# A change to a kernel

A Trainium2 kernel in raw Bass. Each change is traced through the code before it is run; then its result is given, and at the end why.

## The inputs

From the reference program:

~~~python
kernel_name = 'mk_decoder_preln_d2_seqx_r4_e1f229'
~~~

The reference program's inputs, by name, type and shape:

~~~text
x: float32 [8, 512, 256]
ctx_1024: float32 [8, 64, 256]
mask_Bx1xSxS2_bk1: bool [8, 1, 512, 64]
L0_attn_w_q: float32 [256, 1024]
L0_attn_w_k: float32 [256, 1024]
L0_attn_w_v: float32 [256, 1024]
L0_attn_w_proj: float32 [1024, 256]
L0_attn_b_proj: float32 [256]
L0_attn_ln_gamma: float32 [256]
L0_attn_ln_beta: float32 [256]
L0_xattn_Wq: float32 [256, 256]
L0_xattn_bq: float32 [256]
L0_xattn_Wk: float32 [256, 256]
L0_xattn_bk: float32 [256]
L0_xattn_Wv: float32 [256, 256]
L0_xattn_bv: float32 [256]
L0_ffn_W1: float32 [8, 1024, 256]
L0_ffn_b1: float32 [8, 1024]
L0_ffn_W2: float32 [8, 256, 1024]
L0_ffn_b2: float32 [8, 256]
L1_attn_gate_norm_w: float32 [256]
L1_attn_gate_in_norm_w: float32 [256]
L1_attn_gate_w: float32 [8, 256]
L1_attn_gp_norm_w: float32 [8, 256]
L1_attn_gp_w: float32 [8, 1024, 256]
L1_attn_dp_norm_w: float32 [8, 512]
L1_attn_dp_w: float32 [8, 256, 512]
L1_xattn_Wq: float32 [256, 256]
L1_xattn_bq: float32 [256]
L1_xattn_Wk: float32 [256, 256]
L1_xattn_bk: float32 [256]
L1_xattn_Wv: float32 [256, 256]
L1_xattn_bv: float32 [256]
L1_xattn_Wo: float32 [256, 256]
L1_xattn_bo: float32 [256]
L1_ffn_w1: float32 [1024, 256]
L1_ffn_b1: float32 [1024]
L1_ffn_w2: float32 [256, 1024]
L1_ffn_b2: float32 [256]
~~~

## The kernel

This version passes the check below. Parts that the changes do not touch are left out, as marked.

~~~python
from contextlib import ExitStack
import numpy as np
import concourse.bass as bass
from concourse import mybir
F32 = mybir.dt.float32
F16 = mybir.dt.float16
BF16 = mybir.dt.bfloat16
I32 = mybir.dt.int32
U32 = mybir.dt.uint32
U8 = mybir.dt.uint8
ALU = mybir.AluOpType
ACT = mybir.ActivationFunctionType
AX = mybir.AxisListType
# ... lines 14 to 16 left out
P = 128
B, S, D = 8, 512, 256
TT = S // P
NT = B * TT
DC = D // P
SK = 64
ROUND = 1.5 * 2.0 ** 23
# ... lines 24 to 27 left out
        self.X = self.sb("X", [P, NT + TT, D], F32)
# ... lines 29 to 33 left out
    def sb(self, name, shape, dt, ctx=None):
        return (ctx or self.ctx).enter_context(self.nc.sbuf_tensor(name, shape, dt))
    def sem(self, name, ctx=None):
        return (ctx or self.ctx).enter_context(self.nc.semaphore(name))
# ... lines 38 to 43 left out
def row_of(vector):
    return vector.partition_broadcast(P)
class LayerNorm:
    def __init__(self, core, ctx, tag, eps, tiles=TT):
        self.core, self.eps = core, eps
# ... lines 49 to 78 left out
    for _ in steps:
# ... lines 80 to 95 left out
        self.core, self.n = core, n
# ... lines 97 to 122 left out
def load_block(core, x):
    nc = core.nc
    with ExitStack() as ctx:
# ... lines 126 to 128 left out
        with nc.Block() as block:
            @block.sync
            def _(sp):
                sp.dma_start(core.X[:, 0:TT, :], x[0].rearrange("(t p) d -> p t d", p=P)).then_inc(loaded, 16)
                sp.wait_ge(loaded, 16)
            @block.vector
            def _(dve):
                nc.vector.memset(core.X[:, NT:NT + TT, :], 0.0)
                nc.vector.memset(core.ones_row[:], 1.0)
                dve.wait_ge(made, 1)
                nc.vector.tensor_copy(core.ident16[:], core.ident[:])
            @block.gpsimd
            def _(pool):
                nc.gpsimd.memset(core.ident[:], 0.0).then_inc(blank, 1)
                pool.wait_ge(blank, 1)
                nc.gpsimd.affine_select(out=core.ident[:], in_=core.ident[:], compare_op=ALU.not_equal, fill=1.0,
                                        base=0, pattern=[[-1, P]], channel_multiplier=1).then_inc(made, 1)
def self_attention(core, x, w_q, w_k, w_v, w_proj, b_proj, gamma, beta):
    nc, X, ps, ident = core.nc, core.X, core.ps, core.ident
# ... lines 148 to 156 left out
    with ExitStack() as ctx:
        sb = lambda name, shape, dt=F32: core.sb(f"a_{name}", shape, dt, ctx)
        sem = lambda name: core.sem(f"a_{name}", ctx)
        lasting = lambda name: core.sem(f"a_{name}")
# ... lines 161 to 163 left out
        peak, peak_all = sb("peak", [P, 3]), sb("peak_all", [P, 3])
        power, up, down = sb("power", [P, 3], I32), sb("up", [P, 3], I32), sb("down", [P, 3], I32)
# ... lines 166 to 220 left out
        in_order = []
# ... lines 222 to 228 left out
        bank_of = {job: n % 2 for n, job in enumerate(in_order)}
        st_bank = lambda n: ST + (1 if n == H * KT - 1 else n % 3)
        st_free = {H * KT - 1: 2, 1: 2}
        with nc.Block() as block:
            @block.sync
            def _(sp):
# ... lines 235 to 271 left out
            def _(pe):
                def take(bank):
                    pe.wait_ge(job_free[bank], 1)
                    pe.sem_inc(job_free[bank], -1)
# ... lines 276 to 312 left out
                def rows(c, pair):
                    s = c % 2
                    if pair == 0:
                        pe.wait_ge(qd_loaded[s], 16 * 2)
                        pe.sem_inc(qd_loaded[s], -(16 * 2))
                    pe.wait_ge(row_taken, 1)
                    pe.sem_inc(row_taken, -1)
                    for j in (2 * pair, 2 * pair + 1):
                        last = nc.tensor.matmul(ps[:, ROW + j % 2, :], qd[:, s, j, :], qk[:, s, K_HI, :], start=True, stop=True)
                    last.then_inc(row_full, 1)
# ... lines 323 to 436 left out
            def _(act):
# ... lines 438 to 529 left out
            def _(dve):
# ... lines 531 to 734 left out
            def _(pool):
                each = lambda vec: vec[:].unsqueeze(1).broadcast_to([P, TT // 2, D])
                halves = (slice(0, TT // 2), slice(TT // 2, TT))
                def base(half):
# ... lines 739 to 743 left out
                    tiles = halves[half]
# ... lines 745 to 817 left out
class LookAhead:
    def __init__(self, core, ctx, tag, bank):
        self.core, self.bank = core, bank
# ... lines 821 to 826 left out
    def rows(self, dve, b):
        ln, X = self.ln, self.core.X
        ln.statistics(dve, lambda t: X[:, b * TT + t, :])
        ln.inverse_root(dve)
        self.normalise(dve, b)
# ... lines 832 to 845 left out
    def turn_chunk(self, c, bank=None):
        nc, ps, bank = self.core.nc, self.core.ps, self.bank if bank is None else bank
# ... lines 848 to 854 left out
    def chunk_out(self, act, c, bank=None):
        act.wait_ge(self.turned, 1)
        act.sem_inc(self.turned, -1)
        self.core.nc.scalar.activation(self.xnT[:, c, :], self.core.ps[:, self.bank if bank is None else bank, :],
# ... lines 859 to 865 stand in the diff
        self.core, self.slot, self.share = core, routes.slot, routes.share
        sb = lambda name, shape, dt=F32: core.sb(f"gate_{name}", shape, dt, ctx)
        sem = lambda name: core.sem(f"gate_{name}", ctx)
        E, K, T = self.E, self.K, self.ROOM_T
        self.ROOM = min(int(512 * 1.5), NT * P // E)
        self.ROWS = E * self.ROOM
        assert K == routes.K and self.ROWS == routes.ROWS
        self.outbox = routes.outbox
        self.inbox = core.nc.dram_tensor("expert_in", (self.ROWS, D), F32, kind="Internal").ap()
        self.u = sb("u", [P, NT, D])
        self.logits = sb("logits", [P, NT, E])
        self.probs, self.hot, self.before = (sb(n, [P, T, E]) for n in ("probs", "hot", "before"))
# ... lines 878 to 887 left out
        self.zeroed, self.sent = core.sem("gate_zeroed"), core.sem("gate_sent")
        self.every = lambda x: x.unsqueeze(2).broadcast_to([P, x.shape[1], E])
        self.each = lambda x, n: x.unsqueeze(1).broadcast_to([P, n, E])
    def tiles(self, h):
# ... lines 892 to 915 left out
    def less_maximum(self, dve, h):
        nc, logits, top = self.core.nc, self.logits[:, self.tiles(h), :], self.top[:, 0:self.TILES[h]]
        dve.drain()
        nc.vector.tensor_reduce(top, logits, AX.X, ALU.max)
        dve.drain()
        nc.vector.tensor_tensor(logits, logits, self.every(top), ALU.subtract).then_inc(self.less_top, 1)
    def power(self, act, h):
        act.wait_ge(self.less_top, 1)
        act.sem_inc(self.less_top, -1)
        self.core.nc.scalar.activation(self.probs[:, 0:self.TILES[h], :], self.logits[:, self.tiles(h), :], ACT.Exp).then_inc(self.powers, 1)
    def choose(self, dve, h):
# ... lines 927 to 954 left out
    def count(self, pe, h, bank):
        nc, ps, N = self.core.nc, self.core.ps, self.TILES[h] * self.E
        kept = self.kept16[:, 0:self.TILES[h], :].rearrange("p t e -> p (t e)")
        nc.tensor.matmul(ps[:, bank, 0:N], self.upto[:], kept, start=True, stop=True)
        nc.tensor.matmul(ps[:, bank, N:2 * N], self.all16[:], kept, start=True, stop=True).then_inc(self.counts_full, 1)
    def slots(self, dve, h, bank, bank_free=None):
        nc, ps, E, n = self.core.nc, self.core.ps, self.E, self.TILES[h]
        N = n * E
        place, before, hot, sums = (x[:, 0:n] for x in (self.place, self.before, self.hot, self.sums))
# ... lines 964 to 974 left out
        last = nc.vector.tensor_tensor(place, before, upto_count, ALU.add)
# ... lines 976 to 995 left out
    def send(self, pool, h):
        pool.wait_ge(self.slots_made, 1)
        pool.sem_inc(self.slots_made, -1)
        tiles = self.tiles(h)
        for t in range(tiles.start, tiles.stop):
            for i in range(self.K):
                self.core.nc.gpsimd.indirect_dma_start(
                    out=self.inbox, out_offset=bass.IndirectOffsetOnAxis(ap=self.slot[:, i, t:t + 1], axis=0),
                    in_=self.u[:, t, :], in_offset=None, bounds_check=self.ROWS - 1, oob_is_err=False).then_inc(self.sent, 16)
def middle(core, gate, context, w_q, b_q, w_k, b_k, w_v, b_v, w_1, b_1, w_2, b_2, gate_norm, gate_in_norm, gate_w):
    nc, X, ps, ident, ident16 = core.nc, core.X, core.ps, core.ident, core.ident16
# ... lines 1007 to 1009 left out
    FC = F // P
    BANKS, EARLY = 8, 6
# ... lines 1012 to 1018 stand in the diff
        sbf = lambda name, shape, dt=F32: core.sb(f"f_{name}", shape, dt, ctx)
        sem = lambda name: core.sem(f"c_{name}", ctx)
        lasting = lambda name: core.sem(f"c_{name}")
        ln = LayerNorm(core, ctx, "c_ln", 1e-5, NT)
        shift = sb("shift", [P, NT])
        xn, xnT = sb("xn", [P, TT, D]), sb("xnT", [P, DC, S])
        w = sb("w", [P, 3, DC, D])
        peak, step, per_step = (sb(n, [P, 3]) for n in ("peak", "step", "per_step"))
# ... lines 1027 to 1066 left out
        v_ready, squared, per_made, u_made, zeros_made = (semg(n) for n in ("v_ready", "squared", "per_made", "u_made", "zeros_made"))
        r_made, r_turned, r_out, gates_full = (semg(n) for n in ("r_made", "r_turned", "r_out", "gates_full"))
# ... lines 1069 to 1072 left out
        free = [sem(f"free{i}") for i in range(BANKS)]
# ... lines 1074 to 1086 left out
        in_order = []
        for b in range(B + GATE_STEPS):
            if b < B:
                in_order += [("pT", b), ("w2T", b, 0), ("w2T", b, 1)]
            if 1 <= b <= B:
                in_order += [("f_rows", b - 1, 0), ("f_rows", b - 1, 1)]
            if b + 1 < B:
                in_order += [("scores", b + 1)]
            if b < B:
                in_order += [("w2T", b, 2), ("w2T", b, 3), ("av", b, 0), ("av", b, 1)]
            if 0 <= b - GATES < B:
# ... lines 1098 to 1105 stand in the diff
                in_order += [("back", b - 1, 0), ("back", b - 1, 1)]
            if b < B:
                in_order += [("pair", b, 1)]
            if b + 2 < B:
                in_order += [("rows", b + 2, 0), ("rows", b + 2, 1)]
            if b < B:
                in_order += [("wT", b)]
            if 0 <= b - QUANTISE < B:
                in_order += [("gate_rows", b - QUANTISE)]
        bank_of = {job: n % BANKS for n, job in enumerate(in_order)}
        with nc.Block() as block:
            @block.sync
            def _(sp):
# ... lines 1119 to 1121 left out
                for dst, src in ((bq_col, b_q), (bk_col, b_k)):
                    for c in range(DC):
                        sp.dma_start(dst[:, c:c + 1], src[c * P:(c + 1) * P].unsqueeze(1)).then_inc(loaded, 16)
                sp.dma_start(bv_row[:], row_of(b_v)).then_inc(loaded, 16)
                sp.dma_start(gw[:], gate_w).then_inc(gate_loaded, 16)
                sp.dma_start(norm1[:], row_of(gate_norm)).then_inc(gate_loaded, 16)
                sp.dma_start(norm2[:], row_of(gate_in_norm)).then_inc(gate_loaded, 16)
# ... lines 1129 to 1150 left out
            def _(pool):
                gate.masks(pool)
                nc.gpsimd.memset(outT[:].rearrange("p c s -> p (c s)"), 0.0).then_inc(zeros_made, 1)
                pool.wait_ge(cols_out, 1)
                pool.sem_inc(cols_out, -1)
                for b in range(B):
                    if b >= 2:
                        pool.wait_ge(b1_used, 1)
                        pool.sem_inc(b1_used, -1)
                    nc.gpsimd.tensor_copy(w1[:, b % 2, :, D:D + 1], b1_col[:, b * FC:(b + 1) * FC].unsqueeze(2)).then_inc(b1_set, 1)
                pool.wait_ge(b1_used, 2)
                pool.sem_inc(b1_used, -2)
                pool.wait_ge(gate.zeroed, 16 * (E + 1))
                pool.wait_ge(u_made, gate.SEQUENCES[0])
                gate.send(pool, 0)
                pool.wait_ge(u_made, B)
                pool.sem_inc(u_made, -B)
            @block.tensor
            def _(pe):
                def take(bank):
                    pe.wait_ge(free[bank], 1)
                    pe.sem_inc(free[bank], -1)
# ... lines 1173 to 1176 left out
                def rows(b, c, bank):
                    if c == 0:
                        pe.wait_ge(rows_made, 1)
                        pe.sem_inc(rows_made, -1)
                    take(bank)
                    turn_rows(lambda t: xn[:, t, c * P:(c + 1) * P], bank, rows_turned)
# ... lines 1183 to 1231 left out
                def pair(g, m):
# ... lines 1233 to 1369 left out
                for b in range(B + GATE_STEPS):
# ... lines 1371 to 1384 left out
                    if 0 <= b - GATES < B:
                        gates(b - GATES)
# ... lines 1387 to 1397 stand in the diff
                        turn_back(b - 1, 0)
                        turn_back(b - 1, 1)
                    if b < B:
                        pair(b, 1)
# ... lines 1402 to 1411 left out
            def _(act):
                def early_out(dst, src, job, column=None):
                    act.wait_ge(pre_full, 1)
                    act.sem_inc(pre_full, -1)
                    if column is None:
                        nc.scalar.activation(dst, src, ACT.Copy).then_inc(free[early_bank[job]], 1)
                    else:
                        nc.scalar.activation(dst, src, ACT.Identity, bias=column).then_inc(free[early_bank[job]], 1)
# ... lines 1420 to 1432 left out
                def rows_turned_out(c, bank):
                    act.wait_ge(rows_turned, 1)
                    act.sem_inc(rows_turned, -1)
                    nc.scalar.activation(xnT[:, c, :], ps[:, bank, :], ACT.Copy).then_inc(free[bank], 1)
                    act.drain().then_inc(rows_out, 1)
                def f_rows_out(b, c):
# ... lines 1439 to 1441 left out
                    nc.scalar.activation(f_xnT[:, c, :], ps[:, bank, :], ACT.Copy).then_inc(free[bank], 1)
# ... lines 1443 to 1451 left out
                def weights_out(b):
# ... lines 1453 to 1455 left out
                    nc.scalar.activation(probsT[:], ps[0:SK, bank, :], ACT.Copy).then_inc(free[bank], 1)
                    act.drain().then_inc(pT_out, 1)
                def w2_out(g, i):
# ... lines 1459 to 1461 left out
                    nc.scalar.activation(w2T[:, 2 * i:2 * i + 2, :].rearrange("p c h -> p (c h)"), ps[:, bank, :],
                                         ACT.Copy).then_inc(free[bank], 1)
                    act.drain().then_inc(w2T_out, 1)
                def pair_turned(g, m):
# ... lines 1466 to 1469 left out
                    nc.scalar.activation(bias[:, g % 2, m:m + 1], ps[:, bank, D:D + 1], ACT.Identity,
                                         bias=b2_col[:, g * DC + m:g * DC + m + 1]).then_inc(free[bank], 1)
# ... lines 1472 to 1499 left out
                def quantise(b):
                    act.wait_ge(per_made, 1)
                    act.sem_inc(per_made, -1)
# ... lines 1503 to 1508 left out
                    act.drain().then_inc(r_made, 1)
                    act.drain().then_inc(a_used, 1)
                def gate_rows_out(b):
# ... lines 1512 to 1514 left out
                    nc.scalar.activation(g_rT[:].rearrange("p t c q -> p (t c q)"), ps16(bank), ACT.Copy).then_inc(free[bank], 1)
# ... lines 1516 to 1523 left out
                nc.scalar.activation(b2_col[:], ps[:, cols, B * FC:B * (FC + DC)], ACT.Copy).then_inc(free[cols], 1)
# ... lines 1525 to 1541 left out
                for b in range(B + GATE_STEPS):
# ... lines 1543 to 1571 left out
                    if b + 2 < B:
                        for c in range(DC):
                            rows_turned_out(c, bank_of["rows", b + 2, c])
                    if b < B:
                        f_normalise(b)
                        wT_turned(b)
                    if b + 3 < B:
# ... lines 1579 to 1587 stand in the diff
                def statistics(b):
                    for n in range(b * TT, (b + 1) * TT):
                        nc.vector.bn_stats(ln.stats[:, n, :], X[:, n, :])
                def less_maximum(bank):
                    dve.wait_ge(sc_full, 1)
                    dve.sem_inc(sc_full, -1)
                    rows = ps[:, bank, 0:TT * SK].rearrange("p (t k) -> p t k", k=SK)
                    nc.vector.tensor_reduce(top[:], rows, AX.X, ALU.max)
                    dve.drain()
                    nc.vector.tensor_tensor(probs[:], rows, top[:].unsqueeze(2).broadcast_to([P, TT, SK]),
                                            ALU.subtract).then_inc(free[bank], 1)
                    dve.drain().then_inc(less_top, 1)
# ... lines 1600 to 1676 left out
                def add_values(b):
# ... lines 1678 to 1681 left out
                    for i in range(2):
# ... lines 1683 to 1690 left out
                        last.then_inc(free[bank], 1)
# ... lines 1692 to 1698 left out
                def add_outputs(b):
                    for i in range(2):
# ... lines 1701 to 1704 left out
                        nc.vector.tensor_tensor(seq, ps[:, bank, :].rearrange("p (j d) -> p j d", d=D), seq,
                                                ALU.add).then_inc(free[bank], 1)
# ... lines 1707 to 1720 left out
                nc.vector.tensor_reduce(gw_sum[0:E, :], gw[:], AX.X, ALU.add, apply_absolute_value=True).then_inc(gw_part, 1)
# ... lines 1722 to 1737 left out
                nc.vector.tensor_scalar(gw_mean[:], ps[:, early_bank["gw"], 0:1], 1.0 / (E * D), 1e-5, ALU.mult, ALU.max).then_inc(free[early_bank["gw"]], 1)
# ... lines 1739 to 1756 left out
                for i in range(B // 2):
# ... lines 1758 to 1760 left out
                    nc.vector.tensor_tensor(v[:, 2 * i:2 * i + 2, :], ps[0:SK, bank, :].rearrange("p (j d) -> p j d", d=D),
                                            bv_row[0:SK, :].unsqueeze(1).broadcast_to([SK, 2, D]), ALU.add).then_inc(free[bank], 1)
# ... lines 1763 to 1765 left out
                nc.vector.tensor_copy(gwT[:].rearrange("p c e -> p (c e)"), ps[:, early_bank["gwT"], 0:DC * E]).then_inc(free[early_bank["gwT"]], 1)
                gate.numbers(dve)
                less_maximum(early_bank["scores0"])
                for b in range(B + GATE_STEPS):
                    if b + 1 < B:
                        less_maximum(bank_of["scores", b + 1])
# ... lines 1772 to 1793 stand in the diff
    nc.vector.tensor_reduce(peak, rows, AX.X, ALU.max, apply_absolute_value=True)
    dve.drain()
    nc.vector.tensor_scalar(peak, peak, 1e-5, None, ALU.max)
    dve.drain()
    nc.vector.reciprocal(per_step, peak)
    nc.vector.tensor_scalar(step, peak, 1.0 / 127.0, None, ALU.mult)
    dve.drain()
    nc.vector.tensor_scalar(per_step, per_step, 127.0, None, ALU.mult)
    dve.drain()
    for t in range(TT):
        part, factor = scale_tile(t)
        nc.vector.tensor_scalar(part, part, factor, ROUND, ALU.mult, ALU.add)
    dve.drain()
class Routes:
    def __init__(self, core, ctx):
        self.core = core
        self.K = 2
        self.ROWS = NT * P
        self.outbox = core.nc.dram_tensor("expert_out", (self.ROWS + 1, D), F32, kind="Internal").ap()
        self.slot = core.sb("m_slot", [P, self.K, NT + 2 * TT], U32, ctx)
        self.share = core.sb("m_share", [P, self.K, NT + 2 * TT], F32, ctx)
    def prepare(self, ctx):
        self.got = self.core.sb("b_got", [P, self.K, TT, D], F32, ctx)
        self.slot_now = self.core.sb("b_slot_now", [P, self.K, TT], U32, ctx)
        self.fetched = [[self.core.sem(f"b_fetched{i}{t}") for t in range(TT)] for i in range(self.K)]
        self.used = self.core.sem("b_used", ctx)
    def choose(self, pool, b, first=False):
        if not first:
            pool.wait_ge(self.used, self.K * TT)
            pool.sem_inc(self.used, -(self.K * TT))
        self.core.nc.gpsimd.tensor_copy(self.slot_now[:], self.slot[:, :, bass.ds(b * TT, TT)])
        pool.drain()
# ... lines 1826 to 1832 left out
    def add(self, dve, b, choices=range(2)):
# ... lines 1834 to 1845 left out
def experts(core, routes, gate, up_norm, up_w, down_norm, down_w):
    nc, X, ps, ident, ident16 = core.nc, core.X, core.ps, core.ident, core.ident16
    E, I, K = 8, 512, 2
    ROOM = min(int(I * 1.5), NT * P // E)
    ROWS = E * ROOM
    assert ROOM == gate.ROOM
    inbox, outbox = gate.inbox, gate.outbox
    RT = ROOM // P
    assert RT == TT
    O = 2 * I
    OC, IC = O // P, I // P
    ps16 = lambda i: ps[:, i, :].bitcast(BF16)
    with ExitStack() as outer:
# ... lines 1859 to 1864 stand in the diff
            lasting = lambda name: core.sem(f"g_{name}")
            junk = sb("junk", [P, OC * D], BF16)
            BUFFERS = 4
            AHEAD = BUFFERS - 1
            W_UP, W_ALL = OC * D, OC * D + DC * I
            stage = [sb(f"stage{j}", [P, W_ALL]) for j in range(BUFFERS)]
            up = [w[:, 0:W_UP].rearrange("p (c h) -> p c h", h=D) for w in stage]
            down = [w[:, W_UP:W_ALL].rearrange("p (c i) -> p c i", i=I) for w in stage]
            below, w3 = sb("below", [P, W_ALL], BF16), sb("w3", [P, W_ALL], BF16)
            w_sum, half_w, minus_half_w = sb("w_sum", [P, BUFFERS, 2]), sb("half_w", [P, 2]), sb("minus_half_w", [P, 2])
            ones = sb("ones", [P, P])
# ... lines 1876 to 1882 stand in the diff
                    for e in range(E):
                        j = e % BUFFERS
                        if e >= BUFFERS:
                            sp.wait_ge(w_used, 1)
# ... lines 1887 to 1897 stand in the diff
                    gate.power(act, REST)
                    def magnitudes(e):
# ... lines 1900 to 1907 left out
                    def turned_out(e):
                        for i in range(3):
# ... lines 1910 to 1912 left out
                            nc.scalar.activation(dst, ps16(TURNED + i), ACT.Copy).then_inc(w_out, 1)
# ... lines 1914 to 1920 left out
                def _(pe):
# ... lines 1922 to 1954 left out
                def _(dve):
# ... lines 1956 to 1984 left out
                    dve.sem_inc(w3_used, -1)
        with ExitStack() as ctx:
# ... lines 1987 to 2006 stand in the diff
            g_full, y_full, gated_made, h_made = (sem(n) for n in ("g_full", "y_full", "gated_made", "h_made"))
            r2_made, r2_turned, r2_out = sem("r2_made"), sem("r2_turned"), sem("r2_out")
            c_full, c_made, c_stored = (sem(n) for n in ("c_full", "c_made", "c_stored"))
            R2T, RIN, G = 0, 3, 4
# ... lines 2011 to 2044 stand in the diff
                        act.wait_ge(ready, 1)
                        act.sem_inc(ready, -1)
                        nc.scalar.activation(out.rearrange("p t n -> p (t n)"), rows.rearrange("p t n -> p (t n)"), ACT.Identity,
                                             bias=minus_round[:]).then_inc(done, 1)
                    def rows_turned_out():
                        act.wait_ge(r_turned, 1)
                        act.sem_inc(r_turned, -1)
                        nc.scalar.activation(rT[:].rearrange("p t c q -> p (t c q)"), ps16(RIN), ACT.Copy).then_inc(r_out, 1)
                    def gate(j, t):
                        act.wait_ge(g_full, 1)
                        act.sem_inc(g_full, -1)
                        nc.scalar.activation(gated[:, t % 2, :], ps[:, G + 2 * (t % 2), :], ACT.Silu,
                                             scale=step[:, j, t:t + 1]).then_inc(gated_made, 1)
# ... lines 2058 to 2077 left out
                    def expert(j, last, first=False):
# ... lines 2079 to 2084 left out
                        for t in (2, 3):
                            gate(j, t)
# ... lines 2087 to 2093 stand in the diff
                            rows_turned_out()
                            gate((j + 1) % 2, 0)
                            gate((j + 1) % 2, 1)
# ... lines 2097 to 2103 stand in the diff
                    expert(0, last=False, first=True)
                    with act.Fori(0, E // 2 - 2) as pair:
# ... lines 2106 to 2116 left out
                def _(pe):
                    def turn_rows():
                        pe.wait_ge(r_made, 1)
                        pe.sem_inc(r_made, -1)
# ... lines 2121 to 2176 left out
                @block.vector
                def _(dve):
# ... lines 2179 to 2193 stand in the diff
                        dve.wait_ge(y_full, 1)
# ... lines 2195 to 2207 stand in the diff
                        nc.vector.tensor_scalar(value[:], h_squares[:], 1.0 / I, 1e-8, ALU.mult, ALU.add)
                        dve.drain()
                        rsqrt(nc, dve, rstd[:], value[:], half[:], tmp[:])
                        nc.vector.tensor_tensor(h_peak[:], h_peak[:], rstd[:], ALU.mult)
                        dve.drain()
                        nc.vector.tensor_scalar(h_peak[:], h_peak[:], 1e-5, None, ALU.max)
                        dve.drain()
                        nc.vector.reciprocal(per_step[:], h_peak[:])
                        nc.vector.tensor_scalar(h_step[:, j], h_peak[:], 1.0 / 127.0, None, ALU.mult)
                        dve.drain()
                        nc.vector.scalar_tensor_tensor(out=per_step[:], in0=per_step[:], scalar=127.0, in1=rstd[:], op0=ALU.mult, op1=ALU.mult)
                        nc.vector.tensor_scalar(h_step[:, j], h_step[:, j], mean_of(e, 1), None, ALU.mult)
                        dve.drain()
                        for t in range(RT):
# ... lines 2222 to 2239 stand in the diff
                        for j in range(2):
                            expert(pair * 2 + j, j, last=False)
                    expert(E - 2, 0, last=False)
                    expert(E - 1, 1, last=True)
def masked_attention(core, routes, next_weights, context, mask, w_q, b_q, w_k, b_k, w_v, b_v, w_o, b_o):
    nc, X, ps, ident = core.nc, core.X, core.ps, core.ident
# ... lines 2246 to 2251 left out
    with ExitStack() as ctx:
        sb = lambda name, shape, dt=F32: core.sb(f"x_{name}", shape, dt, ctx)
        sem = lambda name: core.sem(f"x_{name}", ctx)
        lasting = lambda name: core.sem(f"x_{name}")
# ... lines 2256 to 2273 left out
        kv_loaded, loaded, made = lasting("kv_loaded"), lasting("loaded"), sem("made")
# ... lines 2275 to 2286 left out
        with nc.Block() as block:
            @block.sync
            def _(sp):
                def load_w(i, done):
                    sp.dma_start(w[:, i], (w_q, w_k, w_v, w_o)[i].rearrange("(c p) n -> p c n", p=P)).then_inc(done, 16)
                def load_column(dst, src, done):
                    for c in range(DC):
                        sp.dma_start(dst[:, c:c + 1], src[c * P:(c + 1) * P].unsqueeze(1)).then_inc(done, 16)
                sp.dma_start(c_rows[:], context.rearrange("b s d -> (b s) d").rearrange("(t p) d -> p t d", p=P)).then_inc(kv_loaded, 16)
                load_w(1, kv_loaded)
                load_column(bk_col, b_k, kv_loaded)
                load_w(2, kv_loaded)
                sp.dma_start(bv_row[:], row_of(b_v)).then_inc(kv_loaded, 16)
                load_w(0, loaded)
                load_column(bq_col, b_q, loaded)
                load_w(3, loaded)
                sp.dma_start(bo_row[:], row_of(b_o)).then_inc(loaded, 16)
                sp.dma_start(mask8[:], mask.rearrange("b o s k -> (b o s) k").rearrange("(t p) k -> p t k", p=P)).then_inc(loaded, 16)
                next_weights.load(sp)
                sp.wait_ge(kv_loaded, 16 * KV_LOADS)
                sp.wait_ge(loaded, 16 * LOADS)
            @block.gpsimd
            def _(pool):
# ... lines 2310 to 2328 left out
                def less_maximum(t):
                    pool.wait_ge(top_made, 1)
                    pool.sem_inc(top_made, -1)
                    nc.gpsimd.tensor_tensor(s[:, t % 2], s[:, t % 2], top[:, t % 2].unsqueeze(2).broadcast_to([P, H, SK]),
                                            ALU.subtract).then_inc(less_top, 1)
# ... lines 2334 to 2352 left out
            def _(pe):
# ... lines 2354 to 2469 left out
            def _(act):
# ... lines 2471 to 2483 left out
                def power(t):
                    act.wait_ge(less_top, 1)
                    act.sem_inc(less_top, -1)
                    flat = s[:, t % 2].rearrange("p h k -> p (h k)")
                    nc.scalar.activation(flat, flat, ACT.Exp).then_inc(powers, 1)
# ... lines 2489 to 2538 left out
            def _(dve):
# ... lines 2540 to 2633 left out
class PairWeights:
    F = 1024
    FC = F // P
# ... lines 2637 to 2642 left out
    def load(self, sp):
        w_1, b_1, w_2, b_2 = self.src
        sp.dma_start(self.w1[:], w_1.rearrange("(c p) h -> p c h", p=P)).then_inc(self.loaded, 16)
        sp.dma_start(self.w2[:], w_2.rearrange("(c p) o -> p c o", p=P)).then_inc(self.loaded, 16)
        sp.dma_start(self.b1_rows[:], b_1.rearrange("(c p) -> c p", p=P)).then_inc(self.loaded, 16)
        sp.dma_start(self.b2_rows[:], b_2.rearrange("(c p) -> c p", p=P)).then_inc(self.loaded, 16)
        sp.wait_ge(self.loaded, 16 * self.LOADS)
def quantised_pair(core, weights, result):
    nc, X, ps, ident, ident16 = core.nc, core.X, core.ps, core.ident, core.ident16
    F, FC = weights.F, weights.FC
# ... lines 2653 to 2656 left out
    with ExitStack() as ctx:
        sb = lambda name, shape, dt=F32: core.sb(f"q_{name}", shape, dt, ctx)
        sem = lambda name: core.sem(f"q_{name}", ctx)
# ... lines 2660 to 2671 left out
        h_peaks, h_peak = sb("h_peaks", [P, B, FC]), sb("h_peak", [P, FC])
# ... lines 2673 to 2679 left out
        per_made, w1_whole, w2_whole, w_turned, w_out = (
            sem(n) for n in ("per_made", "w1_whole", "w2_whole", "w_turned", "w_out"))
# ... lines 2682 to 2690 left out
        ROWS, TURN, OUT, BACK = 4, 2, 4, 6
        BACK_AT = 2
        with nc.Block() as block:
            @block.sync
            def _(sp):
                rows = result.rearrange("b s d -> (b s) d").rearrange("(t p) d -> p t d", p=P)
                for b in range(B):
                    sp.wait_ge(rows_done, 1)
                    sp.sem_inc(rows_done, -1)
                    sp.dma_start(rows[:, b * TT:(b + 1) * TT, :], X[:, b * TT:(b + 1) * TT, :]).then_inc(stored, 16)
                sp.wait_ge(stored, 16 * B)
            @block.tensor
            def _(pe):
# ... lines 2704 to 2822 left out
            def _(act):
                def whole(w, per, w8, n, done):
                    for c in range(n):
                        nc.scalar.activation(w[:, c, :], w[:, c, :], ACT.Identity, scale=per[:, c:c + 1], bias=up[:])
                    act.drain()
                    nc.scalar.activation(w8[:].rearrange("p c n -> p (c n)"), w[:].rearrange("p c n -> p (c n)"), ACT.Identity,
                                         bias=minus_up[:])
                    act.drain().then_inc(done, 1)
# ... lines 2831 to 2903 left out
            def _(dve):
# ... lines 2905 to 3026 left out
        core = Core(nc, ctx)
# ... lines 3028 to 3056 left out
~~~

## The check

Each version is built for the chip and then run in the instruction-level simulator with its race detector on. The run must end, and the outputs must be finite and agree with the reference within bounds. A version can fail by a data race, a semaphore race, a deadlock, NaN or inf, wrong values, a read of memory that it has not written, or a refusal by the build. The simulator fills memory that was never written with NaN and refuses most reads of bytes that still belong to an earlier tile. The race detector takes semaphore waits and drains, with what follows from them, as order. Queue order serves between TensorE's matmuls and transposes, except in the row-tile case below; on another engine it does not order a compute instruction's write after an earlier compute instruction's read, whatever the distance. It also counts as data races, when nothing orders them, two engines on one PSUM bank and 32-partition quadrant, reads included; two matmuls from different row tiles of one tiling mode into one bank and quadrant; and two Pool instructions in which different Q7 cores both read or both write the same 16 partitions, the cores being counted from each operand's start partition. A wait on an engine's compute instruction covers its earlier compute instructions. Most reads of SBUF or PSUM bytes last written under another tensor's name are refused, padding included.

## Change 1, to the kernel above

~~~diff
--- before.py
+++ after.py
@@ -859,7 +859,7 @@
                                        ACT.Copy).then_inc(self.turned_out, 1)
 class GateRows:
     E, K = 8, 2
-    SEQUENCES = (3, B - 3)
+    SEQUENCES = (3, 3, B - 6)
     TILES = tuple(TT * n for n in SEQUENCES)
     ROOM_T = max(TILES)
     def __init__(self, core, routes, ctx):
@@ -1012,7 +1012,8 @@
     E = gate.E
     VALUES, ROOTS, QUANTISE, GATES = 1, 2, 3, 4
     GATE_STEPS = GATES
-    CHOICE = gate.SEQUENCES[0] - 1 + GATES
+    EARLY_PARTS = len(gate.SEQUENCES) - 1
+    CHOICE = [sum(gate.SEQUENCES[:h + 1]) - 1 + GATES for h in range(EARLY_PARTS)]
     ps16 = lambda i: ps[:, i, :].bitcast(BF16)
     with ExitStack() as ctx:
         sb = lambda name, shape, dt=F32: core.sb(f"c_{name}", shape, dt, ctx)
@@ -1098,8 +1099,8 @@
                 in_order += [("gates", b - GATES)]
             if 1 <= b <= B:
                 in_order += [("outT", b - 1, 0), ("outT", b - 1, 1)]
-            if b == CHOICE + 1:
-                in_order += [("counts",)]
+            if b - 1 in CHOICE:
+                in_order += [("counts", CHOICE.index(b - 1))]
             if b < B:
                 in_order += [("pair", b, 0)]
             if 1 <= b <= B:
@@ -1387,11 +1388,12 @@
                     if 1 <= b <= B:
                         for m in range(DC):
                             outputs(b - 1, m)
-                    if b == CHOICE + 1:
+                    if b - 1 in CHOICE:
+                        part = CHOICE.index(b - 1)
                         pe.wait_ge(gate.kept_made, 1)
                         pe.sem_inc(gate.kept_made, -1)
-                        take(bank_of["counts",])
-                        gate.count(pe, 0, bank_of["counts",])
+                        take(bank_of["counts", part])
+                        gate.count(pe, part, bank_of["counts", part])
                     if b < B:
                         pair(b, 0)
                     if 1 <= b <= B:
@@ -1579,9 +1581,11 @@
                         normalise(b + 3)
                     if 0 <= b - QUANTISE < B:
                         gate_rows_out(b - QUANTISE)
+                    if b in CHOICE[1:]:
+                        gate.power(act, CHOICE.index(b))
                     if 0 <= b - QUANTISE < B:
                         experts_rows(b - QUANTISE)
-                    if b == CHOICE:
+                    if b == CHOICE[0]:
                         gate.power(act, 0)
             @block.vector
             def _(dve):
@@ -1772,22 +1776,23 @@
                     if b < B:
                         add_values(b)
                         f_statistics(b)
-                    if b == CHOICE + 1:
-                        gate.choose(dve, 0)
+                    if b - 1 in CHOICE:
+                        gate.choose(dve, CHOICE.index(b - 1))
                     if b >= B and b - ROOTS < B:
                         gate_roots(b - ROOTS)
                     if 1 <= b <= B:
                         add_outputs(b - 1)
                     if 0 <= b - GATES < B:
                         gate_logits(b - GATES)
-                    if b == CHOICE:
-                        gate.less_maximum(dve, 0)
+                    if b in CHOICE:
+                        gate.less_maximum(dve, CHOICE.index(b))
                     if 0 <= b - ROOTS and b < B:
                         gate_roots(b - ROOTS)
                     if 0 <= b - VALUES < B:
                         gate_values(b - VALUES)
-                    if b == CHOICE + 1:
-                        gate.slots(dve, 0, bank_of["counts",], free[bank_of["counts",]])
+                    if b - 1 in CHOICE:
+                        bank = bank_of["counts", CHOICE.index(b - 1)]
+                        gate.slots(dve, CHOICE.index(b - 1), bank, free[bank])
                 dve.wait_ge(a_used, 2)
                 dve.sem_inc(a_used, -2)
 def quantise_rows(nc, dve, rows, peak, step, per_step, scale_tile):
@@ -1859,6 +1864,12 @@
         upT = core.sb("m_upT", [P, E, DC, O], BF16, outer)
         downT = core.sb("m_downT", [P, E, IC, D], BF16, outer)
         w_mean = core.sb("m_w_mean", [P, E, 2], F32, outer)
+        x_in = core.sb("e_x_in", [P, 2, RT, D], F32, outer)
+        up_n = core.sb("e_up_n", [P, E, D], F32, outer)
+        x_loaded = [core.sem(f"e_x_loaded{j}", outer) for j in range(2)]
+        up_loaded, down_loaded = core.sem("e_up_loaded"), core.sem("e_down_loaded")
+        def load(sp, e, j):
+            sp.dma_start(x_in[:, j], inbox[e * ROOM:(e + 1) * ROOM, :].rearrange("(t p) d -> p t d", p=P)).then_inc(x_loaded[j], 16)
         with ExitStack() as ctx:
             sb = lambda name, shape, dt=F32: core.sb(f"g_{name}", shape, dt, ctx)
             sem = lambda name: core.sem(f"g_{name}", ctx)
@@ -1876,7 +1887,7 @@
             w_loaded, w_used = [sem(f"w_loaded{j}") for j in range(BUFFERS)], sem("w_used")
             w_part, w_total, w_round, w_turned, w_out, w3_used = (
                 sem(n) for n in ("w_part", "w_total", "w_round", "w_turned", "w_out", "w3_used"))
-            REST, COUNTS, TURNED = 1, 7, 4
+            REST, COUNTS, TURNED = len(gate.SEQUENCES) - 1, 7, 4
             with nc.Block() as block:
                 @block.sync
                 def _(sp):
@@ -1887,11 +1898,16 @@
                             sp.sem_inc(w_used, -1)
                         sp.dma_start(up[j], up_w[e].rearrange("(c p) h -> p c h", p=P)).then_inc(w_loaded[j], 16)
                         sp.dma_start(down[j], down_w[e].rearrange("(c p) i -> p c i", p=P)).then_inc(w_loaded[j], 16)
+                    sp.dma_start(up_n[:], row_of(up_norm)).then_inc(up_loaded, 16)
+                    sp.wait_ge(gate.sent, 16 * K * NT)
+                    for e in range(2):
+                        load(sp, e, e)
                     sp.wait_ge(w_used, BUFFERS)
                     sp.sem_inc(w_used, -BUFFERS)
                 @block.gpsimd
                 def _(pool):
-                    gate.send(pool, REST)
+                    for part in range(1, REST + 1):
+                        gate.send(pool, part)
                     pool.wait_ge(gate.sent, 16 * K * NT)
                 @block.scalar
                 def _(act):
@@ -1987,20 +2003,20 @@
             sb = lambda name, shape, dt=F32: core.sb(f"e_{name}", shape, dt, ctx)
             sem = lambda name: core.sem(f"e_{name}", ctx)
             lasting = lambda name: core.sem(f"e_{name}")
-            x_in = sb("x_in", [P, 2, RT, D])
-            up_n, down_n = sb("up_n", [P, E, D]), sb("down_n", [P, E, I])
+            down_n = sb("down_n", [P, E, I])
             junk = sb("junk", [P, 2 * I], BF16)
             value, half, tmp, rstd, peak, per_step = (sb(n, [P, RT]) for n in ("value", "half", "tmp", "rstd", "peak", "per_step"))
             h_peak = sb("h_peak", [P, RT])
             h_squares, step, h_step = sb("h_squares", [P, RT]), sb("step", [P, 2, RT]), sb("h_step", [P, 2, RT])
             minus_round = sb("minus_round", [P, 1])
-            a, r, rT = sb("a", [P, RT, D]), sb("r", [P, RT, D], BF16), sb("rT", [P, RT, DC, P], BF16)
+            per_row = sb("per_row", [P, 2, RT])
+            a, r, rT = sb("a", [P, 2, RT, D]), sb("r", [P, RT, D], BF16), sb("rT", [P, RT, DC, P], BF16)
             gated, h = sb("gated", [P, 2, I]), sb("h", [P, RT, I])
             weighed = gate.u[:, 0:4 * RT, :].rearrange("p (j t a) d -> p j t (a d)", j=2, a=2)
             r2, r2T = sb("r2", [P, RT, I], BF16), sb("r2T", [P, RT, IC, P], BF16)
             c_out = sb("c_out", [P, RT, D])
-            up_loaded, down_loaded = lasting("up_loaded"), lasting("down_loaded")
-            x_loaded, x_used = [sem("x_loaded0"), sem("x_loaded1")], sem("x_used")
+            x_used = sem("x_used")
+            rows_weighed, per_made, h_ready, h_weighed = (sem(n) for n in ("rows_weighed", "per_made", "h_ready", "h_weighed"))
             h_squared, h_squared_all = sem("h_squared"), sem("h_squared_all")
             a_round, h_round, made = sem("a_round"), sem("h_round"), sem("made")
             r_made, r_turned, r_out = sem("r_made"), sem("r_turned"), sem("r_out")
@@ -2011,34 +2027,55 @@
             with nc.Block() as block:
                 @block.sync
                 def _(sp):
-                    def load(e, j):
-                        sp.dma_start(x_in[:, j], inbox[bass.ds(e * ROOM, ROOM), :].rearrange("(t p) d -> p t d", p=P)).then_inc(x_loaded[j], 16)
                     def store(e):
                         sp.wait_ge(c_made, RT)
                         sp.sem_inc(c_made, -RT)
                         sp.dma_start(outbox[bass.ds(e * ROOM, ROOM), :].rearrange("(t p) d -> p t d", p=P), c_out[:]).then_inc(c_stored, 16)
-                    load(0, 0)
-                    sp.dma_start(up_n[:], row_of(up_norm)).then_inc(up_loaded, 16)
-                    load(1, 1)
                     sp.dma_start(down_n[:], row_of(down_norm)).then_inc(down_loaded, 16)
-                    sp.wait_ge(x_used, 1)
-                    sp.sem_inc(x_used, -1)
-                    load(2, 0)
-                    with sp.Fori(0, E // 2 - 2) as pair:
-                        for j in range(2):
+                    for e in range(E):
+                        if e + 2 < E:
                             sp.wait_ge(x_used, 1)
                             sp.sem_inc(x_used, -1)
-                            load(pair * 2 + j + 3, (j + 1) % 2)
-                            store(pair * 2 + j)
-                    sp.wait_ge(x_used, 1)
-                    sp.sem_inc(x_used, -1)
-                    load(E - 1, 1)
-                    for e in range(E - 4, E):
+                            load(sp, e + 2, e % 2)
+                        if e >= 2:
+                            store(e - 2)
+                    for e in range(E - 2, E):
                         store(e)
                     sp.wait_ge(x_used, 2)
                     sp.sem_inc(x_used, -2)
                     sp.wait_ge(up_loaded, 16)
                     sp.wait_ge(down_loaded, 16)
+                @block.gpsimd
+                def _(pool):
+                    def weigh_rows(e):
+                        pool.wait_ge(x_loaded[e % 2], 16)
+                        pool.sem_inc(x_loaded[e % 2], -16)
+                        nc.gpsimd.tensor_tensor(a[:, e % 2], x_in[:, e % 2], up_n[:, e, :].unsqueeze(1).broadcast_to([P, RT, D]), ALU.mult)
+                        pool.drain().then_inc(x_used, 1)
+                        pool.drain().then_inc(rows_weighed, 1)
+                    def scale_rows(e):
+                        pool.wait_ge(per_made, 1)
+                        pool.sem_inc(per_made, -1)
+                        for t in range(RT):
+                            nc.gpsimd.tensor_scalar(a[:, e % 2, t, :], a[:, e % 2, t, :], per_row[:, e % 2, t:t + 1], ROUND, ALU.mult, ALU.add)
+                        pool.drain().then_inc(a_round, 1)
+                    def weigh_hidden(e):
+                        pool.wait_ge(h_ready, 1)
+                        pool.sem_inc(h_ready, -1)
+                        nc.gpsimd.tensor_tensor(weighed[:, e % 2, 0:2, :], h[:, 0:2, :], down_n[:, e, :].unsqueeze(1).broadcast_to([P, 2, I]),
+                                                ALU.mult)
+                        pool.drain().then_inc(h_weighed, 1)
+                    pool.wait_ge(up_loaded, 16)
+                    weigh_rows(0)
+                    weigh_rows(1)
+                    scale_rows(0)
+                    pool.wait_ge(down_loaded, 16)
+                    for e in range(E):
+                        if e + 1 < E:
+                            scale_rows(e + 1)
+                        weigh_hidden(e)
+                        if e + 2 < E:
+                            weigh_rows(e + 2)
                 @block.scalar
                 def _(act):
                     def whole(out, rows, ready, done):
@@ -2087,7 +2124,7 @@
                             square_hidden(t)
                         act.drain().then_inc(h_squared_all, 1)
                         if not last:
-                            whole(r[:], a[:], a_round, r_made)
+                            whole(r[:], a[:, (j + 1) % 2], a_round, r_made)
                         if not first:
                             results((j + 1) % 2)
                         if not last:
@@ -2097,7 +2134,7 @@
                     act.sem_inc(c_stored, 16)
                     act.wait_ge(made, 1)
                     act.sem_inc(made, -1)
-                    whole(r[:], a[:], a_round, r_made)
+                    whole(r[:], a[:, 0], a_round, r_made)
                     rows_turned_out()
                     gate(0, 0)
                     gate(0, 1)
@@ -2179,15 +2216,18 @@
                     def mean_of(e, i):
                         return w_mean[:, bass.ds(e, 1), i]
                     def rows(e, j):
-                        dve.wait_ge(x_loaded[j], 16)
-                        dve.sem_inc(x_loaded[j], -16)
-                        for t in range(RT):
-                            nc.vector.tensor_tensor(a[:, t, :], x_in[:, j, t, :], up_n[:, e, :], ALU.mult)
-                        dve.drain().then_inc(x_used, 1)
-                        quantise_rows(nc, dve, a[:], peak[:], step[:, j], per_step[:],
-                                      lambda t: (a[:, t, :], per_step[:, t:t + 1]))
+                        dve.wait_ge(rows_weighed, 1)
+                        dve.sem_inc(rows_weighed, -1)
+                        nc.vector.tensor_reduce(peak[:], a[:, j], AX.X, ALU.max, apply_absolute_value=True)
+                        dve.drain()
+                        nc.vector.tensor_scalar(peak[:], peak[:], 1e-5, None, ALU.max)
+                        dve.drain()
+                        nc.vector.reciprocal(per_row[:, j], peak[:])
+                        nc.vector.tensor_scalar(step[:, j], peak[:], 1.0 / 127.0, None, ALU.mult)
+                        dve.drain()
+                        nc.vector.tensor_scalar(per_row[:, j], per_row[:, j], 127.0, None, ALU.mult)
                         nc.vector.tensor_scalar(step[:, j], step[:, j], mean_of(e, 0), None, ALU.mult)
-                        dve.drain().then_inc(a_round, 1)
+                        dve.drain().then_inc(per_made, 1)
                     def hidden(j, t):
                         dve.wait_ge(gated_made, 1)
                         dve.sem_inc(gated_made, -1)
@@ -2195,13 +2235,15 @@
                         dve.sem_inc(y_full, -1)
                         nc.vector.scalar_tensor_tensor(out=h[:, t, :], in0=ps[:, G + 1 + 2 * (t % 2), :], scalar=step[:, j, t:t + 1],
                                                        in1=gated[:, t % 2, :], op0=ALU.mult, op1=ALU.mult).then_inc(h_made, 1)
-                    def weigh(e, j, tiles):
+                    def weigh(e, j, t):
                         dve.drain()
-                        for t in tiles:
-                            nc.vector.tensor_tensor(weighed[:, j, t, :], h[:, t, :], down_n[:, e, :], ALU.mult)
+                        nc.vector.tensor_tensor(weighed[:, j, t, :], h[:, t, :], down_n[:, e, :], ALU.mult)
                         dve.drain()
-                        part = slice(tiles[0], tiles[-1] + 1)
-                        nc.vector.tensor_reduce(h_peak[:, part], weighed[:, j, part], AX.X, ALU.max, apply_absolute_value=True)
+                        nc.vector.tensor_reduce(h_peak[:, t:t + 1], weighed[:, j, t, :], AX.X, ALU.max, apply_absolute_value=True)
+                    def first_peaks(j):
+                        dve.wait_ge(h_weighed, 1)
+                        dve.sem_inc(h_weighed, -1)
+                        nc.vector.tensor_reduce(h_peak[:, 0:2], weighed[:, j, 0:2], AX.X, ALU.max, apply_absolute_value=True)
                     def hidden_rows(e, j):
                         dve.wait_ge(h_squared_all, 1)
                         dve.sem_inc(h_squared_all, -1)
@@ -2222,18 +2264,18 @@
                             nc.vector.tensor_scalar(weighed[:, j, t, :], weighed[:, j, t, :], per_step[:, t:t + 1], ROUND, ALU.mult, ALU.add)
                         dve.drain().then_inc(h_round, 1)
                     def expert(e, j, last):
+                        if not last:
+                            rows(e + 1, (j + 1) % 2)
                         hidden(j, 0)
                         hidden(j, 1)
-                        weigh(e, j, (0, 1))
-                        if not last:
-                            rows(e + 1, (j + 1) % 2)
+                        dve.drain().then_inc(h_ready, 1)
                         hidden(j, 2)
-                        weigh(e, j, (2,))
+                        weigh(e, j, 2)
+                        first_peaks(j)
                         hidden(j, 3)
-                        weigh(e, j, (3,))
+                        weigh(e, j, 3)
                         hidden_rows(e, j)
                     nc.vector.memset(minus_round[:], -ROUND).then_inc(made, 1)
-                    dve.wait_ge(up_loaded, 16)
                     rows(0, 0)
                     dve.wait_ge(down_loaded, 16)
                     with dve.Fori(0, E // 2 - 1) as pair:
~~~

### Trace

1. The hunks in order.
- `SEQUENCES = (3, 3, B - 6)`: parts of 3, 3, 2 sequences; `TILES` = 12, 12, 8; `ROOM_T` falls from 20 to 12.
- `CHOICE` becomes a list: 2+4 = 6 and 5+4 = 9.
- `in_order`: jobs `("counts", 0)` at b=7 and `("counts", 1)` at b=10. PE, ACT and DVE loops follow.
- `x_in`, `up_n`, `x_loaded`, `up_loaded`, `down_loaded` and `load` move to the outer scope; `REST` becomes 2; SP of the first block loads `up_n`, waits for `gate.sent`, loads experts 0 and 1; Pool sends parts 1 and 2.
- Second block: `a` gets two slots, `per_row` is new, Pool gets `weigh_rows`, `scale_rows`, `weigh_hidden`; ACT reads `a[:, slot]`; DVE `rows`, `weigh`, `first_peaks` and `expert` are reordered.

2. Trips of the middle loop. It runs b = 0..B+GATE_STEPS-1 = 0..11. At b=6 DVE does `less_maximum(0)` after `gate_logits(2)`; ACT does `power(0)` at the end of b=6. At b=7 DVE runs `choose(0)`, PE `count(0)`, DVE `slots(0)`. At b=9 `gate_logits(5)` finishes sequence 5, then `less_maximum(1)`; ACT `power(1)` sits after `gate_rows_out(b - QUANTISE)` with 9-3 = 6 < 8, before `experts_rows(6)`. At b=10 choose, count, slots for part 1. All indices lie inside 12 trips.

3. Can ACT's `power(1)` at b=9 block a thing that DVE needs before `less_maximum(1)`? DVE's `gate_logits(5)` needs PE `gates(5)`, which needs `gate_rows_out(5)` from ACT at b=8. ACT `gate_rows_out(6)` at b=9 is before the power. DVE at b=9 before `less_maximum` does `gate_roots(7)` (b >= B, 9-2 = 7) and `add_outputs` is off, since 9 > B. Those wait on earlier ACT work such as squares; `experts_rows(6)` comes after and belongs to later gates work. Nothing printed waits the wrong way; the middles of these bodies are left out.

4. Banks. `("counts", 1)` is in `in_order` at b=10 after `("gates", 6)`, and PE takes it at the same place, after `gates(6)`. `gate.slots` gets `free[bank]`. Each bank's take and free therefore stay paired. At b=10 no other jobs stand in the list: `f_rows`, `outT`, `pair` and `rows` are off; `gate_rows` needs b-3 < 8, 7 is valid. PE order within b=10: gates(6), counts, gate_rows(7). Matching.

5. Scratch reuse between parts. `probs`, `hot`, `before`, `top`, `kept16` are rooms of 12 tiles shared by all parts. `power(1)` on ACT writes `probs[0:12]` after `less_top`, incremented at b=9 by DVE, whose instructions for `choose(0)` and `slots(0)` at b=7, 8 precede it; a wait on an engine's compute instruction covers its earlier compute instructions. `choose(1)` writes `kept16` at b=10; PE's `count(0)` read was waited for through `counts_full` in `slots(0)`. Part 2's `less_maximum` is in the first block of `experts`, on lines left out, using `REST`. `TILES[2]` = 8 ≤ 12. Counts room: 2·N = 2·96 = 192 columns ≤ 512.

6. Does slot numbering carry over between parts 0, 1, 2? `slots` has lines 964 to 974 and 976 to 995 left out, among them the running sums. With two parts, part 1 had to add part 0's totals. If the code only stores totals when h == 0 and part 1 overwrites them or does not add them, part 2 would be wrong. The diff does not alter `slots` or `choose`, and the lines are unprinted, so no finding rests on them. `tiles(h)` is also left out; with offsets as `sum(TILES[:h])` it generalises, with `h * TILES[0]` it gives 0, 12, 24, which are right here too.

7. `u_made` on Pool in `middle`: `pool.wait_ge(u_made, gate.SEQUENCES[0])` then `gate.send(pool, 0)`, then wait B. Part 1 is sent only in the `experts` block. `slots_made`: part 0 increments at b=7, part 1 at b=10, part 2 in `experts`. Is a wait of `send(0)` met by either increment? Pool in `middle` waits `>= 1` and decrements; part 1's increment at b=10 may come while part 0's is not yet consumed. Value would go to 2 with nothing between DVE's second increment and Pool's first wait. The wait for 1 could then in form be met by two increments.

8. Is it a semaphore race? The increments are both from DVE, in queue order, so the first value 1 always comes from part 0's instruction; the wait at 1 cannot be met by part 1's increment alone. The decrement on Pool against DVE's increment: the existing code has many such credit pairs with depth above one, for example `b1_set`, which Pool raises twice before any consumption, and `x_used`, waited at 2. The same form occurs in `wait_ge(u_made, SEQUENCES[0])` with later increments free to follow. So that pattern closes through the single producer. In `experts`, parts 1 and 2: `send(1)` consumes one, `send(2)` the second.

9. `self.sent`: the count 2·12·16 for part 0 carries across blocks as before. Total is 16·K·NT = 16·2·32 = 1024, waited by Pool and SP.

10. SP's early loads. `wait_ge(gate.sent, 1024)` then `load(sp, 0, 0)` reads `inbox` rows 0..511, all scatters complete; zeroing was waited by Pool through `gate.zeroed` before `send(0)`, so it precedes every scatter. Does SP deadlock? It stands after the weight loop over `E`, where `w_used` pacing is already done except the last BUFFERS; Pool depends on DVE's slots for part 2, not on SP. `x_loaded[j]` is raised by 16 and not waited in the first block; the first wait is Pool's in the second block. `x_loaded` is scoped to `outer`, so it survives. `up_loaded` likewise; SP waits it at the end of the second block, and Pool before `weigh_rows(0)`.

11. Space. `x_in` 2·4·256·4 = 8192 B and `up_n` 8·256·4 = 8192 B now coexist with the first block's buffers: `stage` 4·(2048+1024)·... with OC·D = 8·256 = 2048 and DC·I = 1024, W_ALL = 3072 floats, 12288 B each, 49152 B; `below`, `w3` 6144 B each, 12288; `junk` 4096. Outer: `upT` 8·2·1024·2 = 32768, `downT` 8·4·256·2 = 16384. `X` 36·256·4 = 36864. gate `u` 32768, logits 1024, probs/hot/before now 12·8·4 = 384 each (less than before). Sum: 16384+49152+12288+4096+49152+36864+32768 = 200704 B, plus `ones` 512, gate small tiles, routes `slot`/`share` 2·2·40·4 = 640, idents 768.

12. The limit is about 208 KiB = 212992 B after the 16 KiB scratch, by the Trainium skill's SBUF page. 200704+512+640+768+1024+1152 = 204800. Remainder about 8,000 B for unprinted tiles: masks `upto`, `all16` 256 each, `w_mean` 64, `gw` items belong to middle. `Core` may hold further tiles on lines 28 to 33. Whether `next_weights` (w1 8192 and w2 8192 B) is already allocated is not shown; it is passed to `masked_attention` and may be allocated later. The total cannot be formed exactly. In the second block: outer 49152+16384, `down_n` 16384, `junk` 2048, `a` 8192, `r` 2048, `rT` 2048, `gated` 4096, `h` 8192, `r2`, `r2T` 4096 each, `c_out` 4096, X and u 69632: 190464, below the first block.

13. Pool operands. `tensor_tensor` on SBUF fp32 and `tensor_scalar` with a `[P, 1]` pointer are used with SBUF only. The broadcasts `unsqueeze(1).broadcast_to` give step 0. `weighed[:, e % 2, 0:2, :]` and `h[:, 0:2, :]` have matching `[P, 2, 512]`. Consecutive `tensor_scalar` on Pool touch different t, start partition 0, each core its own partitions. `weigh_rows` to `scale_rows`: drains between.

14. DVE order against Pool, expert e: `rows(e+1)` first, needs `rows_weighed`. Pool startup: weigh 0, weigh 1, scale 0 waits `per_made` from `rows(0)`. Then e=0: scale 1 waits `per_made` of `rows(1)`, DVE does that first in `expert(0)`. Then `weigh_hidden(0)` waits `h_ready`; then `weigh_rows(2)` waits load 2, which SP issues after `x_used`. No cycle. ACT: `a_round` for e=0 in prologue, then in `expert(0)` after four hidden squares reads `a[:, 1]`. `a_round` may reach 1 early, consumed singly.

15. Is `weigh_rows(2)` overwriting `a[:, 0]` ordered after ACT read `a[:, 0]` for r of expert 0? Pool waits `h_ready` of expert 0, which follows `gated_made` from ACT, after `whole(r, a[:, 0])`: ordered. For `weigh_rows(e+2)` slot e%2, ACT's read of expert e's rows precedes its gate(e,0): ordered. `per_row[:, j]` rewritten by `rows(e+2)` after `rows_weighed` of e+2, which follows Pool's scale of e. `weigh_hidden` reads `h[:, 0:2]` while DVE writes `h` 2, 3; next `hidden(0)` of e+1 follows `first_peaks`' wait. `weighed` slot j: previous use by ACT of expert e-2; `whole(r2, weighed[j])` of e-2 must come before; ACT performs it before gates of e, and `h_ready(e)` follows those.

16. `rows(e+1)` writes `step[:, (j+1)%2]` at the beginning of `expert(e)`. Who reads that slot last? Expert e-1: ACT's `gate` with `scale=step[:, j, t:t+1]` and DVE's `hidden`. DVE waited `gated_made` for t=3 of e-1, so ACT is finished. `h_step` is a separate tile. `peak` is DVE only; WAR on DVE: `tensor_reduce(peak)` after earlier reads with drains between.

17. DVE in `first_peaks` writes `h_peak[:, 0:2]`; `weigh(2)` wrote column 2; `hidden_rows` reads them after the `weigh(3)` drain and, by the unprinted lines, more. `h_peak` WAR from the former expert's reads: drains intervene. `rows` inside `dve.Fori` has `mean_of(e, 0)` with `e + 1` dynamic, as before; Pool and SP unroll with Python ints. `step[:, j]` multiply follows a drain. `per_row` in-place multiply also follows one.

18. `x_used`: Pool raises it 8 times; SP takes 6 singly, then 2. Loads into `x_in[:, e % 2]` for e+2 need x_used of e: singly consumed in order. `store(e - 2)` order 0..5, then 6, 7. Load 2 sets `x_loaded[0]` after Pool's decrement: Pool's `sem_inc` precedes `x_used`. Could SP's `store(e-2)` stall loads? At e=2, load(4) waits x_used 3, from `weigh_rows(2)`, at the end of Pool trip 0. Store 0 waits ACT's results of expert 0 in `expert(1)`; load 5 waits after store 0. Expert 1 needs rows(2), already loaded. At e=3, load 5 then store 1, in expert 2, needing rows(3), loaded at e=1. No cycle.

19. Weighing. The riskiest new access is Pool's `weigh_rows(e+2)` over `a[:, e % 2]`, closed by `pool.wait_ge(h_ready, 1)`. The open residue is the first block's SBUF total near the limit and the unprinted carry across three parts in `slots`. No printed line breaks; the forecast is a pass.

Verdict before the run: it passes the check (chance of passing: 69 in 100).

### Result

The version passed the check.

## Why change 1 passed

A near version failed with a data race:

~~~text
RaceCondition: Single-core race (core 0)
WRITE(e_per_row) without proper synchronization with prior op READ(e_per_row) which is Pool instruction #602, but this WRITE is only synchronized with Pool instructions through #601.
Prior Instruction I-26678 :  PL TensorScalarPtr out=[dt.float32@e_a_set:[[2048, 128], [1, 256]]] in=[dt.float32@e_a_set:[[2048, 128], [1, 256]], dt.float32@e_per_row_set:[[4, 128], [1, 1]], 12582912] op0=AluOpType.mult reverse0=False op1=AluOpType.add reverse1=False apply_transpose=False is_tensor_scalar_addr=False is_scalar_tensor_tensor=False is_tensor_tensor_scan=False negate_second_output=False 
[cut]
~~~

From that version to this one:

~~~diff
--- before.py
+++ after.py
@@ -2010,5 +2010,5 @@
             h_squares, step, h_step = sb("h_squares", [P, RT]), sb("step", [P, 2, RT]), sb("h_step", [P, 2, RT])
             minus_round = sb("minus_round", [P, 1])
-            per_row = sb("per_row", [P, RT])
+            per_row = sb("per_row", [P, 2, RT])
             a, r, rT = sb("a", [P, 2, RT, D]), sb("r", [P, RT, D], BF16), sb("rT", [P, RT, DC, P], BF16)
             gated, h = sb("gated", [P, 2, I]), sb("h", [P, RT, I])
@@ -2058,5 +2058,5 @@
                         pool.sem_inc(per_made, -1)
                         for t in range(RT):
-                            nc.gpsimd.tensor_scalar(a[:, e % 2, t, :], a[:, e % 2, t, :], per_row[:, t:t + 1], ROUND, ALU.mult, ALU.add)
+                            nc.gpsimd.tensor_scalar(a[:, e % 2, t, :], a[:, e % 2, t, :], per_row[:, e % 2, t:t + 1], ROUND, ALU.mult, ALU.add)
                         pool.drain().then_inc(a_round, 1)
                     def weigh_hidden(e):
@@ -2223,8 +2223,8 @@
                         nc.vector.tensor_scalar(peak[:], peak[:], 1e-5, None, ALU.max)
                         dve.drain()
-                        nc.vector.reciprocal(per_row[:], peak[:])
+                        nc.vector.reciprocal(per_row[:, j], peak[:])
                         nc.vector.tensor_scalar(step[:, j], peak[:], 1.0 / 127.0, None, ALU.mult)
                         dve.drain()
-                        nc.vector.tensor_scalar(per_row[:], per_row[:], 127.0, None, ALU.mult)
+                        nc.vector.tensor_scalar(per_row[:, j], per_row[:, j], 127.0, None, ALU.mult)
                         nc.vector.tensor_scalar(step[:, j], step[:, j], mean_of(e, 0), None, ALU.mult)
                         dve.drain().then_inc(per_made, 1)
~~~

The weak place is the start of the second block, where the row scales pass from DVE to Pool through `per_row`. Pool issues `weigh_rows(0)`, `weigh_rows(1)`, `scale_rows(0)`. DVE runs `rows(0)`, waits for `down_loaded`, then runs `rows(1)` once `dve.wait_ge(rows_weighed, 1)` is met the second time. That increment comes from `weigh_rows(1)`, which stands before `scale_rows(0)` on Pool, so it does not cover the scaling reads.

In the near version both calls write one `per_row[:]`. The message shows this: the WRITE is ordered only through Pool instruction #601, while #602, a `TensorScalarPtr` reading `e_per_row`, is not covered. #602 is likely the first tile of `scale_rows(0)`; the writer is likely the `reciprocal` of `rows(1)`.

Here `per_row = sb("per_row", [P, 2, RT])` puts `rows(1)` in slot 1. Slot 0 is next written by `rows(2)`, whose third `rows_weighed` increment comes from `weigh_rows(2)`, after `scale_rows(1)` and so after `scale_rows(0)`. Generally `rows(e + 2)` waits for a Pool drain behind `scale_rows(e)`. With one slot the later trips would also have been ordered, since `weigh_rows(e + 1)` then follows `scale_rows(e)`; only the prologue overlapped.

The rule, from the stated check and the message: a wait on an increment of an engine's compute instruction or drain covers that engine's compute instructions up to the incrementing one, not later ones.

On a chip. No chip run of this version is shown, and a pass in the simulator leaves that open.

The trace in hindsight. The forecast was right. Step 15 decided it for `per_row`: "after `rows_weighed` of e+2, which follows Pool's scale of e". It did not note that one slot would fail only for `rows(1)` against `scale_rows(0)`, and step 19 ranked the `a` overwrite as riskier.

Step 5 is false in "`choose(0)` and `slots(0)` at b=7, 8": both stand under `b - 1 in CHOICE`, so both run at b=7 only. Its conclusion stands.

Step 15's account of the `weighed` reuse on ACT and step 6's totals in `slots` rested on left-out lines, as did the small tiles of step 12. The pass settles the SBUF fit at the build and, for the simulator, the carry over three parts and the double credit on `slots_made`.

To carry over. When work is handed to a second engine that runs ahead by one item, check the prologue as well as the steady loop: find whether the increment the writer waits for stands after the reader of the same slot on that engine's queue.
